# A change to a kernel

A Trainium2 kernel in raw Bass. Each change is traced through the code before it is run; then its result is given, and at the end why.

## The inputs

From the reference program:

~~~python
kernel_name = 'mk_sandwich_d1_jaxref_r4_c8e2fa'
_drawn_inputs = setup_inputs
def setup_inputs(seed: int=0):
    np.random.seed(seed)
    _w = jnp.asarray
    def _L0_attn_setup():
        import jax, jax.numpy as jnp
        import numpy as np
        B, N, D = (2, 512, 256)
        H = 16
        HD = D // H
        ROPE_BASE = 10000.0
        def _rotate_half(t):
            t = t.reshape(*t.shape[:-1], -1, 2)
            x1, x2 = (t[..., 0], t[..., 1])
            return jnp.stack((-x2, x1), axis=-1).reshape(*t.shape[:-2], -1)
        def _apply_rope(t, cos, sin):
            return t * cos + _rotate_half(t) * sin
        key = jax.random.key(seed)
        ks = jax.random.split(key, 5)
        s = 0.02
        return {'x': jax.random.normal(ks[0], (B, N, D), dtype=jnp.float32), 'qkv_w': jax.random.normal(ks[1], (3 * D, D), dtype=jnp.float32) * s, 'qkv_b': jax.random.normal(ks[2], (3 * D,), dtype=jnp.float32) * s, 'proj_w': jax.random.normal(ks[3], (D, D), dtype=jnp.float32) * s, 'proj_b': jax.random.normal(ks[4], (D,), dtype=jnp.float32) * s}
    _L0_attn_in = _L0_attn_setup()
    def _L0_ffn_setup():
        import jax, jax.numpy as jnp
        import numpy as np
        D_MODEL, D_FF, RANK = (256, 1024, 64)
        B, S = (4, 1024)
        key = jax.random.key(seed)
        ks = jax.random.split(key, 7)
        return {'x': jax.random.normal(ks[0], (B, S, D_MODEL), dtype=jnp.float32), 'U1': jax.random.normal(ks[1], (D_MODEL, RANK), dtype=jnp.float32) * 0.02, 'V1': jax.random.normal(ks[2], (RANK, D_FF), dtype=jnp.float32) * 0.02, 'b1': jnp.zeros((D_FF,), dtype=jnp.float32), 'U2': jax.random.normal(ks[3], (D_FF, RANK), dtype=jnp.float32) * 0.02, 'V2': jax.random.normal(ks[4], (RANK, D_MODEL), dtype=jnp.float32) * 0.02, 'b2': jnp.zeros((D_MODEL,), dtype=jnp.float32)}
    _L0_ffn_in = _L0_ffn_setup()
    _d = {'L0_attn_x': _L0_attn_in['x'], 'L0_attn_qkv_w': _L0_attn_in['qkv_w'], 'L0_attn_qkv_b': _L0_attn_in['qkv_b'], 'L0_attn_proj_w': _L0_attn_in['proj_w'], 'L0_attn_proj_b': _L0_attn_in['proj_b'], 'L0_ffn_U1': _L0_ffn_in['U1'], 'L0_ffn_V1': _L0_ffn_in['V1'], 'L0_ffn_b1': _L0_ffn_in['b1'], 'L0_ffn_U2': _L0_ffn_in['U2'], 'L0_ffn_V2': _L0_ffn_in['V2'], 'L0_ffn_b2': _L0_ffn_in['b2']}
    _x0 = _d['L0_attn_x']
    _d['L0_attn_x'] = jax.random.normal(jax.random.fold_in(jax.random.key(seed), 1), (8, 1024, 256), dtype=_x0.dtype)
    del _x0
    return _d
def setup_inputs(seed=0):
    import zlib
    import numpy as np
    out = dict(_drawn_inputs(seed))
    spreads = {'L0_ffn_b1': (0.0, 0.1), 'L0_ffn_b2': (0.0, 0.1)}
    factors = {'L0_ffn_U1': 3.368, 'L0_ffn_V1': 3.797}
    for name, (base, spread) in spreads.items():
        noise = np.random.default_rng([zlib.crc32(name.encode()), seed]).standard_normal(out[name].shape)
        drawn = base * np.exp(spread * noise) if base else spread * noise
        out[name] = jnp.asarray(drawn.astype(out[name].dtype))
    for name, factor in factors.items():
        out[name] = (out[name] * factor).astype(out[name].dtype)
    return out
~~~

## The kernel

This version passes the check below. Parts that the changes do not touch are left out, as marked.

~~~python
import numpy as np
import concourse.bass as bass
from concourse import mybir
from contextlib import ExitStack
class Sig:
    def __init__(self, handle):
        self.h, self.n = handle, 0
    def now(self):
        return self, self.n
class Line:
    def __init__(self):
        self.steps, self.seen = [], {}
    def wait(self, *events):
        for e in events:
            if e is None:
                continue
            sig, value = e
            if value > self.seen.get(id(sig), 0):
                self.seen[id(sig)] = value
                self.steps.append((None, sig, value))
    def do(self, fn, sig=None, inc=1):
        self.steps.append((fn, sig, inc))
        if sig is None:
            return None
        sig.n += inc
        return sig, sig.n
    def run(self, eng):
        for fn, sig, value in self.steps:
            if fn is None:
                eng.wait_ge(sig.h, value)
            else:
                ins = fn(eng)
                if sig is not None:
                    ins.then_inc(sig.h, value)
def block_kernel(nc, x, w_qkv, b_qk, b_v, w_proj, b_proj, u1, v1, b1, u2, v2, b2,
                 tab_cos, tab_sin, tri, eye, out):
    fp32, bf16, fp32r = mybir.dt.float32, mybir.dt.bfloat16, mybir.dt.float32r
    ALU, ACT, AX = mybir.AluOpType, mybir.ActivationFunctionType, mybir.AxisListType
    NB, NT, D, FF, RK = 8, 1024, 256, 1024, 64
    NG = 4 * NB
    TERMS_Q, TERMS_K = (0, 0, 0, 1, 1, 2), (0, 1, 2, 0, 1, 0)
    EPS = 1e-5
    SLOTS = 12
    LAG = 3
    LEAD = 15
    LOAD = 21
    WIDTHS = [(0, 0), (0, 1), (0, 2), (0, 3)] + [(1, j) for j in range(8)]
# ... lines 48 to 53 stand in the diff
    mid_rows = mid.rearrange("(c t p) d -> c p t d", p=128, t=4)
    out_rows = out.rearrange("b (c t p) d -> (b c) p t d", p=128, t=4)
    with ExitStack() as ctx:
        used = []
        def sem(name):
            used.append(Sig(ctx.enter_context(nc.semaphore(name))))
            return used[-1]
        with ExitStack() as mem:
            def sb(name, shape, dt=fp32):
                return mem.enter_context(nc.sbuf_tensor(name, shape, dt))
            XH = sb("XH", [128, 4, D])
            XT = sb("XT", [128, 2, NT])
            EO = sb("EO", [128, 4, 512])
            TA = sb("TA", [128, 2, 512])
            TB = sb("TB", [128, 2, 512])
            PARTS = sb("PARTS", [128, 3, 4, 512], bf16)
            WQ = sb("WQ", [128, 2, 768])
            COS = sb("COS", [128, NT])
            SIN = sb("SIN", [128, NT])
            X = [sb("X0", [128, 8, D]), None, sb("X2", [128, 8, D])]
            QK = [None] * 3
            for i in (2, 0, 1):
                QK[i] = sb(f"QK{i}", [99, 2, 4, NT], bf16)
            PB = [sb(f"PB{i}", [128, 4, 512]) for i in range(4)]
            V = [sb(f"V{i}", [128, 8, 16, 17]) for i in range(2)]
            BQ = sb("BQ", [128, 4])
            BQS = sb("BQS", [128, 4])
            BV = sb("BV", [128, 2])
            BVW = sb("BVW", [128, 2, 128])
            TRI = sb("TRI", [128, 512])
# ... lines 84 to 89 left out
            M = [sb(f"M{i}", [128, 4, 8]) for i in range(2)]
            MB = [sb(f"MB{i}", [128, 4, 4]) for i in range(2)]
            NR = sb("NR", [128, 32])
            NS = [sb(f"NS{i}", [128, 96], bf16) for i in range(2)]
            NSROW = [sb(f"NSROW{i}", [96, 128], bf16) for i in range(2)]
            X[1] = sb("X1", [128, 8, D])
            OT = [sb(f"OT{i}", [128, 512]) for i in range(1)]
            AT = sb("AT", [128, 8, D])
            ATT = sb("ATT", [128, 2, 512])
            YS = [sb(f"Y{i}", [128, 4, D]) for i in range(2)]
            WP = sb("WP", [128, 2, D])
            BP = sb("BP", [128, D])
            IDF = sb("IDF", [128, 128])
            HALF = sb("HALF", [128, 4])
# ... lines 104 to 106 left out
        NP = NB
        def sb(name, shape, dt=fp32):
            return ctx.enter_context(nc.sbuf_tensor(name, shape, dt))
# ... lines 110 to 116 left out
        B2 = sb("F_B2", [128, D])
# ... lines 118 to 125 left out
        FXH = [sb(f"F_XH{i}", [128, 4, D]) for i in range(4)]
        V1S = FXH[3][:, :, :].rearrange("p a d -> p (a d)")
        X1 = [sb(f"F_X{i}", [128, 2, 4, D]) for i in range(3)]
        H = [sb("F_H0", [128, 2, 8, 512])]
        YF = [[sb(f"F_Y{n}{i}", [128, 8] + w) for n, w in (("ST", [6]), ("MV", [2]), ("VE", []), ("RS", []), ("NM", []))]
              for i in range(2)]
        H += [sb("F_H1", [128, 2, 8, 512])]
        X1 += [sb(f"F_X{i}", [128, 2, 4, D]) for i in (3, 4)]
        FQ = [sb(f"F_Q{i}", [128, 512]) for i in range(2)]
        FY = [sb(f"F_Y{i}", [128, 2, 4, D]) for i in range(2)]
        MX = [ctx.enter_context(nc.psum_tensor(f"MX{i}", [128, 512], fp32)) for i in range(3)]
        SS = [ctx.enter_context(nc.psum_tensor(f"SS{i}", [128, 512], fp32)) for i in range(3)]
        PV = ctx.enter_context(nc.psum_tensor("PV", [128, 512], fp32))
        MI = ctx.enter_context(nc.psum_tensor("MI", [128, 512], fp32))
        TP, PP, QP = MX
# ... lines 141 to 146 stand in the diff
        s_ln = sem("s_ln")
        s_pow = sem("s_pow")
        s_xh = sem("s_xhat")
        s_mi = sem("s_misc_pe")
# ... lines 151 to 159 stand in the diff
        s_mc = sem("s_max_chain")
        s_st = sem("s_score_pe")
        s_ex = sem("s_exp")
        s_sel = sem("s_select")
        s_pv = sem("s_pv")
        s_ot = sem("s_out_copy")
        s_y = sem("s_y")
        s_yn = sem("s_ynorm")
        s_pw2 = sem("s_pow2")
        s_res = sem("s_residual")
# ... lines 170 to 203 stand in the diff
                e1 = dve.do(lambda e, j=j: e.bn_stats(stat[:, j, :], src(j)), sig)
            return e1
        def deviation(stats, free, stat, mv, ve, rs, sig, s_pw):
            dve.wait(stats)
            for j in range(4):
                e1 = dve.do(lambda e, j=j: e.bn_aggr(mv[:, j, :], stat[:, j, :]), sig)
            dve.wait(e1)
            e2 = dve.do(lambda e: e.tensor_scalar(ve[:, :], mv[:, :, 1], EPS, None, ALU.add), sig)
            dve.wait(free)
            pool.wait(e2, free)
            return pool.do(lambda e: e.tensor_tensor(rs[:, :], ve[:, :], HALF[:, :], ALU.pow), s_pw)
        v_done = {}
        part_done = {}
        load_done = {}
        xt_free = {}
        def prep(b):
            xb = X[b % 3]
            cell = {}
# ... lines 222 to 228 stand in the diff
                    cell["pow"] = deviation(cell["st"], ev.get("xh"), ST, MV, VE, RS, s_ln, s_pow)
                def rows(j0):
                    def start():
                        if j0 == 0:
                            dve.wait(cell["pow"])
                            cell["nm"] = dve.do(lambda e: e.scalar_tensor_tensor(
                                out=NM[:, :], in0=MV[:, :, 0], scalar=-1.0, in1=RS[:, :],
                                op0=ALU.mult, op1=ALU.mult), s_ln)
                        act.wait(cell["nm"], cell.get("xh_free"))
                        for j in (j0, j0 + 1):
                            ev["xh"] = cell["xh"] = act.do(lambda e, j=j: e.activation(
                                XH[:, j, :], xb[:, 4 * c + j, :], ACT.Identity,
                                scale=RS[:, j:j + 1], bias=NM[:, j:j + 1]), s_xh)
                    return start, None
                return stats(0), stats(2), (start, None), rows(0), rows(2)
            def bank():
                n = cell["n"] = cell.get("n", -1) + 1 if b == 0 else 0
                where, key = [(ev, "misc")] + [(ev, ("ss", i)) for i in range(3)] + [(ev["mx"], i) for i in range(3)], n % 7
# ... lines 247 to 250 left out
                held = store[name] if name in (0, 1, 2) else store.get(name)
                return ([MI] + SS + MX)[key], held, freed
            def xt(c, k):
                def start():
                    m, free, _ = cell["bank"] = bank()
                    pe.wait(cell["xh"], free)
                    for j in range(4):
                        fn = (lambda e, j=j: e.transpose(m[:, 128 * j:128 * j + 128],
                                                         XH[:, j, 128 * k:128 * k + 128], IDF[:, :]))
                        cell["xh_free"] = pe.do(fn, s_mi if j == 3 else None)
                def finish():
                    act.wait(cell["xh_free"], v_done.get(b - 1))
                    m, _, freed = cell["bank"]
                    cell["xt", c] = freed(act.do(lambda e: e.activation(
                        XT[:, k, 512 * c:512 * c + 512], m[:, :], ACT.Copy), s_mia))
                return start, finish
# ... lines 267 to 273 stand in the diff
                            start=(k == 0), stop=(k == 1)))
                        cell["qk"] = pe.do(fn, s_mi if k == 1 else None)
                def finish():
                    act.wait(cell["qk"], ev.get(("eo", m // 2)))
                    m_, _, freed = cell["bank"]
                    cell["eo", m] = freed(act.do(lambda e: e.activation(
                        EO[:, m, :], m_[:, :], ACT.Identity, bias=BQS[:, m:m + 1],
                        scale=0.25 if m < 2 else 1.0), s_mia))
# ... lines 282 to 317 stand in the diff
                            lambda e: e.tensor_tensor(part(2), pair, part(1), ALU.subtract), sig)
                    else:
                        sp.wait(cell["c", p], load_done.get(4 * (b - 2) + 3), ev.get(("parts", p)))
                        for s in range(3):
                            for a in range(2):
                                dst = split[b % 2, s, p, :, 8 * a:8 * a + 8, 512 * c:512 * c + 512]
                                ev["parts", p] = part_done[b, p, c] = dma(
                                    dst.rearrange("h f t -> h f t"), PARTS[:, s, 2 * p + a, :], s_out[p])
                return start, None
            def values(j0):
                def start():
                    m_, free, _ = cell["bank"] = bank()
                    pe.wait(cell["xt", 0], cell["xt", 1], free)
                    for j in (j0, j0 + 1):
                        for k in range(2):
                            fn = (lambda e, j=j, k=k: e.matmul(
                                m_[:, 256 * (j - j0):256 * (j - j0) + 256], XT[:, k, 128 * j:128 * j + 128],
                                WQ[:, k, 512:768], start=(k == 0), stop=(k == 1)))
                            cell["v"] = pe.do(fn, s_mi if (j, k) == (j0 + 1, 1) else None)
                    if j0 == 6:
                        v_done[b] = cell["v"]
                def finish():
                    act.wait(cell["v"], ev.get(("pv", b - 2)))
                    m_, _, freed = cell["bank"]
                    ev["v", b] = freed(act.do(lambda e: e.activation(
                        V[b % 2][:, j0:j0 + 2, :, 0:16],
                        m_[:, :].rearrange("p (j h d) -> p j h d", j=2, h=16), ACT.Copy), s_mia))
                return start, finish
            def start_load():
                if b >= 2:
                    sp.wait(ev.get(("res", b - 3)))
                    dma(xb[:, :, :], x_rows[b], s_x[b % 3])
                cell["x"] = s_x[b % 3].now()
            load = (start_load, None)
            l0, l1 = ln(0), ln(1)
            at = [(0, 1, l0[0]), (0, 3, l0[1]), (1, 1, l0[2]), (3, 1, l0[3]), (4, 1, l0[4]), (5, 0, xt(0, 0)),
                  (4, 3, l1[0]), (5, 1, l1[1]), (5, 3, l1[2]), (6, 0, xt(0, 1)), (7, 1, l1[3]), (8, 1, l1[4])]
            for c in range(2):
                z = 17 * c
                at += [(z + 7, 0, qk(c, 0)), (z + 8, 0, qk(c, 1)), (z + 10, 0, qk(c, 2)), (z + 11, 0, qk(c, 3))]
                at += [(z + 9 + n, 1, rope(c, 0, n)) for n in range(3)]
                at += [(z + 13 + n, 1, rope(c, 1, n)) for n in range(3)]
                at += [(z + 13, 3, parts(c, 0, 0)), (z + 17, 3, parts(c, 1, 0)), (z + 16, 1, parts(c, 0, 1)),
                       (z + 18, 1, parts(c, 1, 1)), (z + 18, 3, parts(c, 0, 2)), (z + 19, 1, parts(c, 0, 3)),
                       (z + 20, 3, parts(c, 1, 2)), (z + 21, 1, parts(c, 1, 3)), (z + 21, 3, parts(c, 0, 4)),
# ... lines 363 to 394 stand in the diff
            acc = MB[g % 2][:, h, t - 4:t - 3] if part else M[g % 2][:, h, t:t + 1]
            if diag:
                ev["mx"][i] = max_ev[g] = dve.do(lambda e: e.tensor_tensor_reduce(
                    MX[i][:, 0:n], MX[i][:, 0:n], TRI[:, 512 - n:512], 1.0, -3.0e38, ALU.add, ALU.max, acc), s_mv)
            else:
                ev["mx"][i] = max_ev[g] = dve.do(lambda e: e.tensor_reduce(acc, MX[i][:, 0:n], AX.X, ALU.max), s_mv)
        def chain(g):
            m, mb, ns, row = M[g % 2], MB[g % 2], NS[g % 2], NSROW[g % 2]
            cell = {}
            flat = m[:, :, :].rearrange("p h t -> p (h t)")
            def start():
                dve.wait(max_ev[g], ev.get(("ns", g - 2)))
                e1 = dve.do(lambda e: e.tensor_tensor(m[:, :, 4:8], m[:, :, 4:8], mb[:, :, :], ALU.max), s_mc)
                dve.wait(e1)
                e1 = dve.do(lambda e: e.tensor_scalar(ns[:, 0:32], flat, -1.0, None, ALU.mult), s_mc)
                dve.wait(e1)
                e1 = ev["chain", g] = dve.do(lambda e: e.scalar_tensor_tensor(
                    out=NR[:, :], in0=flat, scalar=-1.0, in1=ns[:, 0:32], op0=ALU.mult, op1=ALU.subtract), s_mc)
# ... lines 413 to 415 left out
                cell["ns"] = dve.do(lambda e: e.tensor_tensor(ns[:, 64:96], NR[:, :], ns[:, 32:64], ALU.subtract), s_mc)
            def turn():
                pe.wait(cell["ns"], ev["misc"])
                cell["t"] = ev["ns", g] = pe.do(lambda e: e.transpose(
                    MI[0:96, 0:64].bitcast(bf16), ns[:, :], IDB[:, :]), s_mi)
            def finish():
                act.wait(cell["t"], shift_done.get(g - 2))
                ev["misc"] = e1 = act.do(lambda e: e.activation(row[:, :], MI[0:96, 0:64].bitcast(bf16), ACT.Copy), s_mia)
                sp.wait(e1, ev.get(("qk", g - 3)))
                for s in range(3):
                    shift_done[g] = dma(QK[g % 3][96 + s:97 + s, 0, :, :].rearrange("a h (t p) -> a (h t) p", p=128),
                                        row[32 * s:32 * s + 32, :], s_sh[g % 3])
            return (start, None), (turn, finish)
        st_count = [0]
        def score(g, s, h):
            c, j = WIDTHS[s]
            r, off = QK[g % 3], max(0, 128 * (j - 4 * c))
# ... lines 433 to 435 left out
            buf = PB[(SLOTS * g + s) % 4]
            pe.wait(shift_done[g], load_done[g], ev.get(("ss", i)))
# ... lines 438 to 440 left out
            if s == SLOTS - 1:
                ev["qk", g] = e1
            act.wait(e1, ev["pb"][(SLOTS * g + s) % 4])
# ... lines 444 to 452 left out
        def product(g, s):
# ... lines 454 to 456 left out
            k = (SLOTS * g + s) % 4
            buf, b = PB[k], g // 4
            pe.wait(ev["p", g, s], ev["v", b], ev.get("pvbank"), s_pv0.now())
# ... lines 460 to 464 left out
            if s == SLOTS - 1 and g % 4 == 3:
                ev["pv", b] = e1
            if j == 4 * c + 3:
# ... lines 468 to 470 left out
                act.wait(e1, ev.get(("ot", n - 1)))
                e2 = ev["pvbank"] = act.do(lambda e: e.activation(o[:, :], PV[:, :], ACT.Copy), s_ot)
                def start():
                    pe.wait(e2, ev["misc"])
                    for q in range(4):
                        ev["ot", n] = pe.do(lambda e, q=q: e.transpose(
                            MI[:, 128 * q:128 * q + 128], o[:, 128 * q:128 * q + 128], IDF[:, :]),
                            s_mi if q == 3 else None)
                def finish():
                    v4 = MI[:, :].rearrange("p (q h d) -> p q h d", q=4, h=4)
                    dve.wait(ev["ot", n], ev.get(("att", c)))
                    e3 = dve.do(lambda e: e.reciprocal(RC[:, :, :].unsqueeze(3), v4[:, :, :, 16:17]), s_y)
                    dve.wait(e3)
                    h0 = 64 * (g % 4)
                    ev["misc"] = ev["at", b, c] = dve.do(lambda e: e.tensor_tensor(
                        AT[:, 4 * c:4 * c + 4, h0:h0 + 64].rearrange("p q (h d) -> p q h d", h=4),
                        v4[:, :, :, 0:16], RC[:, :, :].unsqueeze(3).to_broadcast([128, 4, 4, 16]), ALU.mult), s_y)
                return start, finish
            return None
        def post(b, c):
            cell = {}
            Y = YS[c]
            ST2, MV2, VE2, RS2, NM2 = YSTAT[c]
            def turn(k):
                def start():
                    pe.wait(ev["at", b, c], ev["misc"])
                    for q in range(4):
                        cell["t"] = pe.do(lambda e, q=q: e.transpose(
                            MI[:, 128 * q:128 * q + 128], AT[:, 4 * c + q, 128 * k:128 * k + 128], IDF[:, :]),
                            s_mi if q == 3 else None)
                    ev["att", c] = cell["t"]
                def finish():
                    act.wait(cell["t"], ev.get("attfree"))
                    ev["misc"] = cell["att"] = act.do(lambda e: e.activation(ATT[:, k, :], MI[:, :], ACT.Copy), s_mia)
                return start, finish
            def proj(q0):
                def start():
                    pe.wait(cell["att"], ev["misc"])
# ... lines 509 to 515 left out
                def finish():
                    dve.wait(cell["p"], ev.get(("yfree", c)))
                    for q in (q0, q0 + 1):
                        ev["misc"] = cell["y"] = dve.do(lambda e, q=q: e.tensor_tensor(
                            Y[:, q, :], MI[:, 256 * (q - q0):256 * (q - q0) + 256], BP[:, :], ALU.add), s_y)
# ... lines 521 to 528 left out
            def rows(j0):
                def start():
                    if j0 == 0:
                        dve.wait(cell["pow"])
                        cell["nm"] = dve.do(lambda e: e.scalar_tensor_tensor(
                            out=NM2[:, :], in0=MV2[:, :, 0], scalar=-1.0, in1=RS2[:, :],
                            op0=ALU.mult, op1=ALU.mult), s_y)
                    act.wait(cell["nm"])
                    for j in (j0, j0 + 1):
                        ev["yn", c] = cell["y"] = act.do(lambda e, j=j: e.activation(
                            Y[:, j, :], Y[:, j, :], ACT.Identity,
                            scale=RS2[:, j:j + 1], bias=NM2[:, j:j + 1]), s_yn)
                return start, None
            def residual(j0):
                def start():
# ... lines 544 to 546 left out
                    if j0 == 2:
                        sp.wait(ev["res", b], ev.get(("yfree", c)))
# ... lines 549 to 555 left out
        f_w, f_c = sem("f_weights"), sem("f_consts")
        f_x = [sem(f"f_x{i}") for i in range(5)]
        f_ln, f_pow, f_xh, f_t, f_xt = sem("f_ln"), sem("f_pow"), sem("f_xhat"), sem("f_turn"), sem("f_xt")
        f_u1, f_r, f_s, f_v1, f_g = sem("f_u1"), sem("f_round"), sem("f_rest"), sem("f_v1"), sem("f_gelu")
        f_u2, f_q, f_v2, f_y, f_yn = sem("f_u2"), sem("f_q"), sem("f_v2"), sem("f_y"), sem("f_ynorm")
        f_p2, f_res, f_resv, f_ya = sem("f_pow2"), sem("f_residual"), sem("f_residual_dve"), sem("f_ynorm_act")
        f_o = [sem(f"f_out{i}") for i in range(2)]
        x_ev = {}
        def load_x(i):
            sp.wait(ev["mid", i, 0], ev["mid", i, 1])
# ... lines 566 to 569 left out
        def front(i, a):
# ... lines 571 to 573 left out
            def s0():
# ... lines 575 to 583 left out
                cell["pow"] = pool.do(lambda e: e.tensor_tensor(FRS[:, :], FVE[:, :], FHALF[:, 0:4], ALU.pow), f_pow)
            def s1():
# ... lines 586 to 589 left out
                dve.wait(e1, fe.get(("t", n - 4)))
# ... lines 591 to 593 left out
            def turn(k):
                def f():
                    pe.wait(cell["xh"], fe.get("xt"))
# ... lines 597 to 600 left out
                    act.wait(fe["t"], fe.get("u1"))
                    fe["xt"] = act.do(lambda e: e.activation(FXT[:, k, :], TP[:, :], ACT.Copy), f_xt)
                return f
            def s4():
                pe.wait(fe["xt"], fe.get("pp"))
# ... lines 606 to 609 left out
                dve.wait(fe["u1"], fe.get(("v1", n - 4)))
# ... lines 611 to 616 left out
        def up(i, a, f):
# ... lines 618 to 621 left out
            pe.wait(fe["p", n], fe.get(("g", m)))
# ... lines 623 to 625 left out
            act.wait(e1, fe.get(("u2", i - 2)))
            fe["g", m] = fe["h", i, f] = act.do(lambda e: e.activation(
                H[i % 2][:, a, f, :], GP[m][:, :], ACT.Gelu_apprx_tanh, bias=B1[:, f:f + 1]), f_g)
        def down(i, f):
            pe.wait(fe["h", i, f], fe.get("q"))
# ... lines 631 to 634 left out
            if f == 7:
                fe["u2", i] = e1
                act.wait(e1, fe.get(("v2", i - 2)))
                fe["q"] = fe["q", i] = act.do(lambda e: e.activation(FQ[i % 2][:, :], QP[:, :], ACT.Copy), f_q)
        def back(i):
# ... lines 640 to 643 left out
            def rows(j):
                def f():
                    pe.wait(fe["q", i], fe.get(("yp", j % 2)))
                    e1 = fe["v2", i] = pe.do(lambda e: e.matmul(
                        YP[j % 2][:, :], FQ[i % 2][:, 128 * j:128 * j + 128], V2[:, :], start=True, stop=True), f_v2)
                    dve.wait(e1, fe.get(("o", i - 2)))
                    e1 = fe["yp", j % 2] = dve.do(lambda e: e.tensor_tensor(
                        y[:, :, j, :], YP[j % 2][:, :].rearrange("p (a d) -> p a d", a=2),
                        B2[:, :].unsqueeze(1).to_broadcast([128, 2, D]), ALU.add), f_y)
                    dve.wait(e1)
                    for a in range(2):
                        cell["s"] = dve.do(lambda e, a=a: e.bn_stats(ST2[:, 4 * a + j, :], y[:, a, j, :]), f_yn)
                return f
            def spread(js):
                def f():
                    n = len(js)
                    def part(buf):
                        return buf[:, :].rearrange("p (a j) -> p a j", a=2)[:, :, js[0]:js[0] + n]
# ... lines 662 to 678 left out
            def norm(js, a):
                line = act if i == NP - 1 and a == 0 else dve
                adder = dve if i == NP - 1 and a == 0 else pool
                def f():
                    cell.pop("shifts", lambda: None)()
                    line.wait(cell["nm"])
# ... lines 685 to 699 left out
                    sp.wait(e3)
# ... lines 701 to 704 left out
            if i < NP - 1:
                js = halves[0]
                return [rows(0), rows(1), rows(2), rows(3), spread(js), norm(js, 0), norm(js, 1)]
            first, second = halves
            return [rows(0), rows(1), spread(first), rows(2), norm(first, 1), norm(first, 0), rows(3),
                    spread(second), norm(second, 1), norm(second, 0)]
        def forward():
            sp.wait(*before(1))
# ... lines 713 to 715 left out
            for a in range(2):
                dma(V1S[64 * a:64 * a + 64, :], v1, f_w)
            x_ev[0] = load_x(0)
            dma(FIDF[:, :], eye, f_w)
            for a in range(2):
                dma(U1[:, :, 64 * a:64 * a + 64], u1.rearrange("(k p) n -> p k n", p=128), f_w)
            dma(B1[:, :], b1, f_w)
            dma(U2[:, :, :], u2.rearrange("(f p) n -> p f n", p=128), f_w)
            dma(B2[:, :], b2.partition_broadcast(128), f_w)
            sp.wait(e_c)
            for a in range(2):
                e_w = dma(V2[64 * a:64 * a + 64, 256 * a:256 * a + 256], v2, f_w)
# ... lines 728 to 730 left out
            for line in (pe, dve, act, pool):
                line.wait(*before(1))
# ... lines 733 to 735 left out
            e1 = dve.do(lambda e: e.tensor_tensor(V1B[:, :], V1S[:, :], V1A[:, :].bitcast(fp32), ALU.subtract), f_c)
            for line in (pe, act, pool):
                line.wait(e_w, e1)
# ... lines 739 to 749 left out
            for line in (pe, act):
                line.wait(*before(1))
            nothing = [lambda: None]
            for i in range(NP):
                if i == 1:
                    for line in (pe, dve, act, pool, sp):
                        line.wait(*before(1))
                    x_ev[3] = load_x(3)
                    x_ev[4] = load_x(4)
                f = {a: fronts.get((i + 1, a), ([], nothing * 3))[1] for a in range(2)}
                n = [fronts.get(p, (nothing * 2, []))[0] for p in ((i + 2, 0), (i + 1, 1))]
# ... lines 761 to 778 left out
        per = 4 * SLOTS
        jobs, early = {}, {}
        def plan(t, h, unit):
            jobs.setdefault((t, h), []).append(unit)
        for b in range(NB):
            load, units = prep(b)
            if b < 2:
                load()
            else:
                early[per * (b - 1) - 24] = load
            if b == 0:
                first = [u for _, _, u in sorted(units, key=lambda u: u[:2])]
            else:
                for t, h, u in units:
                    plan(per * (b - 1) - 20 + t, h, u)
            for c in range(2):
                for t, h, u in post(b, c):
                    plan(t, h, u)
        pending = []
        def finish():
            while pending:
                f = pending.pop()
                if f:
                    f()
        def run(unit):
            finish()
            unit[0]()
            pending.append(unit[1])
# ... lines 807 to 813 stand in the diff
        def before(slots):
            return snaps[-1 - slots]
        for t in range(-20, last):
            if t == -20:
                for tt in sorted(k for k in loads if k < t):
                    load_group(loads.pop(tt))
            if t in early:
                early[t]()
            if t in loads:
                load_group(loads.pop(t))
            g, s = divmod(t, SLOTS)
            gm, sm = divmod(t + LEAD, SLOTS)
            gp, sp_ = divmod(t - LAG, SLOTS)
            busy, maxing, multiplying = 0 <= g < NG, 0 <= gm < NG, 0 <= gp < NG
            snaps.append([s.now() for s in signals])
            after = None
            for h in range(4):
# ... lines 831 to 840 left out
                if h == 1 and multiplying:
                    after = product(gp, sp_)
                    if after:
                        plan(t + 1, 2, after)
            if maxing and sm == SLOTS - 1:
                a, bb = chain(gm)
                a[0]()
                plan(t + 1, 2, bb)
        finish()
        assert not jobs
        for _ in forwards:
            pass
        sp.wait(s_mid[0].now(), s_mid[1].now(), f_o[0].now(), f_o[1].now())
        with nc.Block() as block:
            block.sync(sp.run)
# ... lines 856 to 859 left out
def kernel(**inputs):
# ... lines 861 to 864 left out
    H, HD, N = 16, 16, 1024
# ... lines 866 to 868 left out
    rows = pairs(w[0:256]) + pairs(w[256:512]) + [w[512:768]]
# ... lines 870 to 872 left out
    tri = np.zeros((128, 512), np.float32)
    tri[:, 384:] = np.where(np.arange(128)[None, :] > np.arange(128)[:, None], np.float32(-3.0e38), np.float32(0))
    given = {
        "x": a["L0_attn_x"],
        "w_qkv": np.concatenate(rows, 0).T,
        "b_qk": np.concatenate(cols, 1),
        "b_v": bias[512:768].reshape(2, 128).T,
        "w_proj": a["L0_attn_proj_w"].T,
# ... lines 881 to 887 left out
        "tab_cos": np.tile(np.cos(angle).T.astype(np.float32), (H, 1)),
        "tab_sin": np.tile(np.sin(angle).T.astype(np.float32), (H, 1)),
        "tri": tri,
        "eye": np.eye(128, dtype=np.float32),
    }
    arrays, args = {}, []
    for name, v in given.items():
        v = np.ascontiguousarray(v)
        arrays[name] = v
        args.append(nc.dram_tensor(name, v.shape, mybir.dt.from_np(v.dtype), kind="ExternalInput").ap())
# ... lines 898 to 901 left out
~~~

## The check

Each version is built for the chip and then run in the instruction-level simulator with its race detector on. The run must end, and the outputs must be finite and agree with the reference within bounds. A version can fail by a data race, a semaphore race, a deadlock, NaN or inf, wrong values, a read of memory that it has not written, or a refusal by the build. The simulator fills memory that was never written with NaN and refuses most reads of bytes that still belong to an earlier tile.

## Change 1, to the kernel above

~~~diff
--- before.py
+++ after.py
@@ -48,6 +48,7 @@
     MAXES = [(3, 0), (4, 0), (2, 0), (5, 0), (0, 0), (4, 1), (1, 0), (6, 0), (6, 1), (5, 1), (7, 0), (7, 1)]
     STEPS = {(358, 1), (373, 0)} | {(374 + n // 2, 2 * (n % 2)) for n in range(13)} | {
         (t, h) for t in range(386, 400) for h in range(4)}
+    FIRST = [(t, 0) for t in range(4)] + [m for m in MAXES if m[0] >= 4]
     split = nc.dram_tensor("split_parts", (2, 3, 2, 16, 16, NT), bf16, kind="Internal").ap()
     mid = nc.dram_tensor("block_mid", (NB * NT, D), fp32, kind="Internal").ap()
     x_rows = x.rearrange("b (t p) d -> b p t d", p=128)
@@ -141,6 +142,7 @@
         GP, YP = SS, [PV, MI]
         pe, dve, act, pool, sp = (Line() for _ in range(5))
         s_wt = sem("s_weights")
+        s_wq, s_tab, s_wp, s_x0, s_ones = sem("s_w_qkv"), sem("s_tables"), sem("s_w_proj"), sem("s_x_first"), sem("s_ones")
         s_x = [sem(f"s_x{i}") for i in range(3)]
         s_cst = sem("s_consts")
         s_pv0 = sem("s_pv_zero")
@@ -151,9 +153,10 @@
         s_mia = sem("s_misc_act")
         s_miv = sem("s_misc_dve")
         s_rope, s_rope0 = sem("s_rope"), sem("s_rope0")
-        s_cast = sem("s_cast")
+        s_cast, s_cast0 = sem("s_cast"), sem("s_cast0")
         s_out = [sem(f"s_parts{i}") for i in range(2)]
         s_ld = [sem(f"s_load{i}") for i in range(3)]
+        s_ld0 = sem("s_load_first")
         s_sh = [sem(f"s_shift{i}") for i in range(3)]
         s_mx = sem("s_max_pe")
         s_mv = sem("s_max_dve")
@@ -170,34 +173,33 @@
         s_mid = [sem(f"s_mid{i}") for i in range(2)]
         def dma(dst, src, sig):
             return sp.do(lambda e: e.dma_start(dst, src), sig, 16)
-        dma(X[0][:, :, :], x_rows[0], s_x[0])
-        for dst, src in ((IDF[:, :], eye), (WQ[:, :, :], w_qkv.rearrange("(k p) n -> p k n", p=128)),
-                         (BQ[:, :], b_qk), (COS[:, :], tab_cos), (SIN[:, :], tab_sin),
-                         (BV[:, :], b_v), (TRI[:, :], tri),
-                         (WP[:, :, :], w_proj.rearrange("(k p) n -> p k n", p=128)),
+        x_first = []
+        for dst, src in ((IDF[:, :], eye), (BQ[:, :], b_qk)):
+            ev_eye = dma(dst, src, s_wt)
+        x_first.append(dma(X[0][:, 0:4, :], x_rows[0][:, 0:4, :], s_x0))
+        ev_wq = dma(WQ[:, :, :], w_qkv.rearrange("(k p) n -> p k n", p=128), s_wq)
+        x_first.append(dma(X[0][:, 4:8, :], x_rows[0][:, 4:8, :], s_x[0]))
+        for dst, src in ((COS[:, :], tab_cos), (SIN[:, :], tab_sin)):
+            ev_tab = dma(dst, src, s_tab)
+        for dst, src in ((TRI[:, :], tri), (BV[:, :], b_v), (WP[:, :, :], w_proj.rearrange("(k p) n -> p k n", p=128)),
                          (BP[:, :], b_proj.partition_broadcast(128))):
-            ev_w = dma(dst, src, s_wt)
-        dma(X[1][:, :, :], x_rows[1], s_x[1])
-        dve.do(lambda e: e.memset(HALF[:, :], -0.5), s_cst)
-        for q in QK:
-            dve.do(lambda e, q=q: e.memset(q[96:99, 1, :, :], 1.0), s_cst)
+            ev_w = dma(dst, src, s_wp)
+        ev_half = dve.do(lambda e: e.memset(HALF[:, :], -0.5), s_cst)
+        ev_one = dve.do(lambda e: e.memset(QK[0][96:99, 1, 0:1, :], 1.0), s_cst)
+        pool.wait(ev_half)
         for v in V:
             dve.do(lambda e, v=v: e.memset(v[:, :, :, 16:17], 1.0), s_cst)
         dve.do(lambda e: e.memset(PV[:, :], 0.0), s_pv0)
-        dve.wait(ev_w)
+        dve.wait(ev_eye)
         dve.do(lambda e: e.tensor_copy(IDB[:, :], IDF[:, :]), s_cst)
         dve.do(lambda e: e.tensor_scalar(BQS[:, 0:2], BQ[:, 0:2], 0.25, None, ALU.mult), s_cst)
-        dve.do(lambda e: e.tensor_copy(BQS[:, 2:4], BQ[:, 2:4]), s_cst)
-        e1 = dve.do(lambda e: e.tensor_copy(BVW[:, :, :], BV[:, :].unsqueeze(2).to_broadcast([128, 2, 128])), s_cst)
-        pe.wait(e1, ev_w)
-        for k in range(2):
-            e1 = pe.do(lambda e, k=k: e.matmul(MI[:, 0:D], BVW[:, k, :], WP[:, k, :],
-                                               start=(k == 0), stop=(k == 1)), s_mi if k else None)
-        dve.wait(e1)
-        dve.do(lambda e: e.tensor_tensor(BP[:, :], MI[:, 0:D], BP[:, :], ALU.add), s_cst)
-        ev_c = s_cst.now()
-        for line in (pe, act, pool, sp):
-            line.wait(ev_w, ev_c)
+        ev_c = dve.do(lambda e: e.tensor_copy(BQS[:, 2:4], BQ[:, 2:4]), s_cst)
+        act.wait(ev_c)
+        pe.wait(ev_eye, ev_c)
+        sp.wait(ev_one)
+        for q, h0 in zip(QK, (1, 0, 0)):
+            ev_ones = dma(q[96:99, 1, h0:4, :], QK[0][96:99, 1, 0:1, :].to_broadcast([3, 4 - h0, NT]), s_ones)
+        dma(X[1][:, :, :], x_rows[1], s_x[1])
         ev = {"misc": None,  "mx": [None] * 3, "pb": [None] * 4, "pair": 0}
         def statistics(stat, src, sig, j0):
             for j in (j0, j0 + 1):
@@ -222,7 +224,7 @@
             def ln(c):
                 def stats(j0):
                     def start():
-                        dve.wait(cell["x"])
+                        dve.wait(x_first[c] if b == 0 else cell["x"])
                         cell["st"] = statistics(ST, lambda j: xb[:, 4 * c + j, :], s_ln, j0)
                     return start, None
                 def start():
@@ -267,7 +269,7 @@
             def qk(c, m):
                 def start():
                     m_, free, _ = cell["bank"] = bank()
-                    pe.wait(cell["xt", c], free)
+                    pe.wait(cell["xt", c], ev_wq, free)
                     for k in range(2):
                         fn = (lambda e, k=k: e.matmul(
                             m_[:, :], WQ[:, k, 128 * m:128 * m + 128], XT[:, k, 512 * c:512 * c + 512],
@@ -282,36 +284,47 @@
                 return start, finish
             def bc(tab, c):
                 return tab[:, 512 * c:512 * c + 512].unsqueeze(1).to_broadcast([128, 2, 512])
+            def helper(c, p):
+                if b == 0 and c != p:
+                    return pool, s_rope, (TA, TB)
+                if b == 0:
+                    return dve, s_rope0, [Y[:, :, :].rearrange("p a d -> p (a d)").rearrange("p (a t) -> p a t", a=2) for Y in YS]
+                return pool, s_rope, (TA, TB)
             def rope(c, p, n):
                 pair = EO[:, 2 * p:2 * p + 2, :]
-                line, sig = (dve, s_rope0) if b == 0 and p == 0 else (pool, s_rope)
+                line, sig, (ta, tb) = helper(c, p)
                 def start():
                     if n == 0:
-                        line.wait(cell["eo", 2 * p], cell["eo", 2 * p + 1], ev.get("rope"))
-                        cell["r"] = line.do(lambda e: e.tensor_tensor(TA[:, :, :], pair, bc(COS, c), ALU.mult), sig)
+                        line.wait(cell["eo", 2 * p], cell["eo", 2 * p + 1], ev.get(("rope", sig)), ev_tab)
+                        cell["r"] = line.do(lambda e: e.tensor_tensor(ta[:, :, :], pair, bc(COS, c), ALU.mult), sig)
                     elif n == 1:
-                        cell["r"] = line.do(lambda e: e.tensor_tensor(TB[:, :, :], pair, bc(SIN, c), ALU.mult), sig)
+                        cell["r"] = line.do(lambda e: e.tensor_tensor(tb[:, :, :], pair, bc(SIN, c), ALU.mult), sig)
                     elif n == 2:
                         line.wait(cell["r"])
-                        line.do(lambda e: e.tensor_tensor(EO[:, 2 * p, :], TA[:, 0, :], TB[:, 1, :], ALU.subtract), sig)
-                        ev["rope"] = cell["rr", p] = line.do(lambda e: e.tensor_tensor(
-                            EO[:, 2 * p + 1, :], TA[:, 1, :], TB[:, 0, :], ALU.add), sig)
+                        line.do(lambda e: e.tensor_tensor(EO[:, 2 * p, :], ta[:, 0, :], tb[:, 1, :], ALU.subtract), sig)
+                        ev["rope", sig] = cell["rr", p] = line.do(lambda e: e.tensor_tensor(
+                            EO[:, 2 * p + 1, :], ta[:, 1, :], tb[:, 0, :], ALU.add), sig)
                 return start, None
             def parts(c, p, n):
                 pair = EO[:, 2 * p:2 * p + 2, :]
                 def part(s):
                     return PARTS[:, s, 2 * p:2 * p + 2, :]
-                line, sig = (dve, s_rope0) if b == 0 and p == 0 else (pool, s_rope)
+                line, sig, _ = helper(c, p)
+                casts = act if b == 0 and line is pool else dve
+                def cast(dst):
+                    if casts is act:
+                        return act.do(lambda e: e.activation(dst, pair, ACT.Copy), s_cast0)
+                    return dve.do(lambda e: e.tensor_copy(dst, pair), s_cast)
                 def start():
                     if n == 0:
-                        dve.wait(cell["rr", p], ev.get(("parts", p)))
-                        cell["c", p] = dve.do(lambda e: e.tensor_copy(part(0), pair), s_cast)
+                        casts.wait(cell["rr", p], ev.get(("parts", p)))
+                        cell["c", p] = cast(part(0))
                     elif n == 1:
                         line.wait(cell["c", p])
                         cell["c", p] = line.do(lambda e: e.tensor_tensor(pair, pair, part(0), ALU.subtract), sig)
                     elif n == 2:
-                        dve.wait(cell["c", p])
-                        cell["c", p] = dve.do(lambda e: e.tensor_copy(part(1), pair), s_cast)
+                        casts.wait(cell["c", p])
+                        cell["c", p] = cast(part(1))
                     elif n == 3:
                         line.wait(cell["c", p])
                         ev["eo", p] = cell["c", p] = line.do(
@@ -363,32 +376,46 @@
                        (z + 23, 3, parts(c, 1, 4))]
             at += [(13, 0, xt(1, 0)), (14, 0, xt(1, 1))]
             at += [(30 + j, 0, values(j)) for j in (0, 2, 4, 6)]
+            if b == 0:
+                at = [(0, l0[0]), (1, l0[1]), (2, l0[2]), (3, l0[3]), (4, l0[4]), (5, xt(0, 0)), (6, xt(0, 1)),
+                      (7, l1[0]), (8, l1[1]), (9, l1[2]), (10, qk(0, 2)), (11, l1[3]), (12, qk(0, 3)), (13, l1[4]),
+                      (14, qk(0, 0)), (15, rope(0, 1, 0)), (16, rope(0, 1, 1)), (17, rope(0, 1, 2)), (18, qk(0, 1)),
+                      (19, xt(1, 0)), (20, rope(0, 0, 0)), (21, rope(0, 0, 1)), (22, rope(0, 0, 2)), (23, xt(1, 1)),
+                      (24, parts(0, 0, 0)), (25, parts(0, 0, 1)), (26, parts(0, 0, 2)), (27, parts(0, 0, 3)),
+                      (28, parts(0, 0, 4)), (29, parts(0, 1, 0)), (30, parts(0, 1, 1)), (31, parts(0, 1, 2)),
+                      (32, parts(0, 1, 3)), (33, parts(0, 1, 4)), (34, (lambda: load_group(0, 0), None)),
+                      (35, qk(1, 0)), (36, qk(1, 1)), (37, values(0)), (38, qk(1, 2)), (39, qk(1, 3)),
+                      (40, rope(1, 0, 0)), (41, rope(1, 0, 1)), (42, rope(1, 0, 2)), (43, values(2)),
+                      (44, rope(1, 1, 0)), (45, rope(1, 1, 1)), (46, rope(1, 1, 2)),
+                      (47, parts(1, 1, 0)), (48, parts(1, 1, 1)), (49, parts(1, 1, 2)), (50, parts(1, 1, 3)),
+                      (51, parts(1, 1, 4)), (52, values(4)), (53, parts(1, 0, 0)), (54, parts(1, 0, 1)),
+                      (55, parts(1, 0, 2)), (56, parts(1, 0, 3)), (57, parts(1, 0, 4)), (58, values(6)),
+                      (59, (lambda: load_group(0, 1), None))]
+                return load[0], [(n, 0, u) for n, u in at]
             return load[0], at
-        def load_group(g):
+        def load_group(g, c=None):
             b, slot = g // 4, g % 3
             h0 = 4 * (g % 4)
-            sp.wait(*(part_done[b, p, c] for p in range(2) for c in range(2)), ev.get(("qk", g - 3)))
+            cs = range(2) if c is None else (c,)
+            span = slice(0, NT) if c is None else slice(512 * c, 512 * c + 512)
+            sp.wait(*(part_done[b, p, i] for p in range(2) for i in cs), ev.get(("qk", g - 3)))
             r = QK[slot]
-            def rows(which, row, s0, n, same):
-                src = split[b % 2, s0, which, h0:h0 + 4, :, :].rearrange("h f t -> f h t")
-                for i in range(n):
-                    if not same:
-                        src = split[b % 2, s0 + i, which, h0:h0 + 4, :, :].rearrange("h f t -> f h t")
-                    dma(r[row + 16 * i:row + 16 * i + 16, which, :, :], src, s_ld[slot])
+            sig = s_ld0 if c == 0 else s_ld[slot]
             for t in range(6):
-                rows(0, 16 * t, TERMS_Q[t], 1, True)
-                rows(1, 16 * t, TERMS_K[t], 1, True)
-            load_done[g] = s_ld[slot].now()
+                for which, terms in ((0, TERMS_Q), (1, TERMS_K)):
+                    src = split[b % 2, terms[t], which, h0:h0 + 4, :, span].rearrange("h f t -> f h t")
+                    dma(r[16 * t:16 * t + 16, which, :, span], src, sig)
+            load_done[g, c] = load_done[g] = sig.now()
         max_ev = {}
         shift_done = {}
         def max_piece(g, s, h):
-            t, part = MAXES[s]
+            t, part = (MAXES if g else FIRST)[s]
             r = QK[g % 3]
             i = (48 * g + 4 * s + h) % 3
             k0 = 512 * part if t >= 4 else 0
             n = 512 if (t >= 4 and part == 0) else 128 * (t % 4 + 1)
             diag = t < 4 or part == 1
-            pe.wait(load_done[g], ev["mx"][i])
+            pe.wait(load_done[g, 0] if g == 0 and t < 4 else load_done[g], ev["mx"][i])
             e1 = pe.do(lambda e: e.matmul(MX[i][:, 0:n], r[0:96, 0, h, 128 * t:128 * t + 128],
                                           r[0:96, 1, h, k0:k0 + n], start=True, stop=True), s_mx)
             dve.wait(e1, ev.get(("chain", g - 2)))
@@ -807,7 +834,20 @@
         for u in first:
             run(u)
         finish()
-        loads = {SLOTS * g - LOAD: g for g in range(NG)}
+        pe.wait(ev_ones)
+        dve.wait(ev_w)
+        ev_bvw = dve.do(lambda e: e.tensor_copy(BVW[:, :, :], BV[:, :].unsqueeze(2).to_broadcast([128, 2, 128])), s_cst)
+        def fold():
+            pe.wait(ev_bvw, ev_w, ev["misc"])
+            for k in range(2):
+                fold_done[0] = pe.do(lambda e, k=k: e.matmul(MI[:, 0:D], BVW[:, k, :], WP[:, k, :],
+                                                             start=(k == 0), stop=(k == 1)), s_mi if k else None)
+        def folded():
+            dve.wait(fold_done[0])
+            ev["misc"] = dve.do(lambda e: e.tensor_tensor(BP[:, :], MI[:, 0:D], BP[:, :], ALU.add), s_cst)
+        fold_done = [None]
+        plan(20, 2, (fold, folded))
+        loads = {SLOTS * g - LOAD: g for g in range(1, NG)}
         last = max(t for t, _ in jobs) + 1
         snaps, forwards = [], forward()
         end = SLOTS * NG
~~~

### Trace

1. The diff, hunk by hunk.
- `FIRST`: a new order of max pieces for group 0.
- New semaphores `s_wq`, `s_tab`, `s_wp`, `s_x0`, `s_ones`, `s_cast0`, `s_ld0`.
- Prologue: loads split over several semaphores, `X[0]` in two halves. The ones rows of `QK` now come from one memset and three SBUF-to-SBUF DMAs. The `BVW`/`BP` fold and the wait `line.wait(ev_w, ev_c)` on pe, act, pool, sp are removed.
- `stats`: b == 0 waits `x_first[c]`.
- `qk`: adds `ev_wq`.
- `helper`, `rope`, `parts`: for b == 0, c == p runs on dve with `YS` as scratch; c != p runs on pool with `TA`/`TB` and casts on act.
- New unit order for b == 0, with `load_group(0, 0)` and `load_group(0, 1)` inside it.
- `load_group`: column span, `s_ld0` for c == 0.
- `max_piece`: `FIRST`, and `load_done[0, 0]` for t < 4.
- Tail: `pe.wait(ev_ones)`, `dve.wait(ev_w)`, `BVW` copy, fold planned at (20, 2), `loads` from g = 1.

2. The ones DMAs. `ev_one` is the memset of `QK[0][96:99, 1, 0:1, :]`, `s_cst` = 2, and sp waits it. `QK` is the list [QK0, QK1, QK2], so `zip(QK, (1, 0, 0))` gives:
- QK0: destination heads 1:4, shape [3, 3, 1024], source `to_broadcast([3, 3, NT])`.
- QK1 and QK2: heads 0:4, shape [3, 4, 1024].
Does a DMA overwrite its own source? The source is head 0 of QK0 and the QK0 destination starts at head 1, so they are disjoint. Is the repeated source legal? The Trainium skill, "DMA: Bandwidth & Descriptors", allows a source that repeats and forbids only a destination element named twice. Partitions come from dim 0, the last dim is a contiguous 2048-byte run, and both sides are bf16, so no cast is asked of sp. `s_ones` ends at 48 and `pe.wait(ev_ones)` asks for 48, the full count. The shift rows write index 0 of dim 1, the ones index 1. Closed by `sp.wait(ev_one)` and `pe.wait(ev_ones)`.

3. DMA semaphores, partial or full waits?
- `s_wt`: two DMAs, `ev_eye` = 32. `s_tab`: `ev_tab` = 32. `s_wp`: four DMAs, `ev_w` = 64. `s_wq`, `s_x0`: 16 each.
- `s_x[0]`: 16 from the second half, then 32 at b = 3, issued after `sp.wait(ev.get(("res", 0)))`.
- `s_x[1]`: issued in the prologue before `prep(1)` samples `now()` = 16.
- `s_ld0`: 12 DMAs, 192. `s_ld[0]`: 192 at unit 59; group 3 adds to it after `ev["qk", 0]`.
Each wait names a total with no later DMA in flight.

4. Waits lost with the removed barrier.
- `HALF` on pool: `pool.wait(ev_half)`.
- `IDF`, `IDB` on pe: `pe.wait(ev_eye, ev_c)`. `s_cst` runs HALF 1, one 2, V 3 and 4, IDB 5, BQS 6 and 7, so `ev_c` = 7.
- `BQS` on act: `act.wait(ev_c)`.
- The V ones column read by pe: counts 3 and 4 lie below 7.
- `WQ` in `qk`: `ev_wq`. `WQ[:, k, 512:768]` in `values`: first at unit 37 on pe, after `qk(0, 2)` at unit 10 waited `ev_wq`.
- `COS`, `SIN`: `ev_tab` at n == 0 on each line.
- `TRI` on dve: `dve.wait(ev_w)` stands before the main loop and thus before the first `max_piece`.
- `WP` in `proj` (lines left out): pe waits `ev_w` in `fold` at t = 20.
None stays open.

5. The fold. `BVW` copy follows `dve.wait(ev_w)`. `fold` waits `ev_bvw`, `ev_w`, `ev["misc"]` before writing `MI`. `folded` waits the k = 1 matmul, which carries `s_mi`, and sets `ev["misc"]`. `run` calls `finish()` first, so `folded` is recorded before the next unit. Is `BP` read before it is folded? `post(0, c)` needs `ev["at", 0, c]` of group 3, t ≥ 36, and pe waits `ev["misc"]` values on `s_cst` or later links of that chain. The printed `ev["misc"]` chain orders the read after `folded`.

6. `EO` and `PARTS` for b == 0.
- (c=0, p=1) pool: `eo 2`, `eo 3` from units 10 and 12 are finished before unit 15 starts. (0, 0) dve: `eo 0`, `eo 1` finished by the start of units 15 and 19, rope at 20.
- `qk(1, 0..1)` finish waits `ev["eo", 0]` from unit 27; `qk(1, 2..3)` waits `ev["eo", 1]` from unit 32.
- Casts for c = 1 wait `ev["parts", p]`, the six DMAs of c = 0 on `s_out[p]`, 96.
- `cell["r"]` is written and consumed in three consecutive units each time.
- Pool operands `TA`, `TB`, `EO`, `PARTS` are SBUF; the act cast reads SBUF fp32 and writes bf16.

7. Scratch reuse. Key `("rope", sig)`: dve (1, 1) at unit 44 waits `ev["rope", s_rope0]` from unit 22; pool (1, 0) at unit 40 waits the one from unit 17; b = 1 waits the one from unit 42. `YS[i]` is [128, 4, 256], 1024 values, viewed as [128, 2, 512], written at n = 0, 1 before n = 2 reads. Does `post(0, c)` overwrite `Y` unordered against those reads? Unit 46 increments `s_rope0`; dve waits `cell["rr", 1]` at unit 47 (casts is dve there), which retires both reads before any later dve write of `Y`.

8. `XT` and the PSUM rotation. `xt(1, k)` writes columns 512:1024 while `qk(0, m)` reads 0:512, disjoint. `values(0)` at unit 37 needs `cell["xt", 0]` and `cell["xt", 1]`, set by units 6 and 23 finishing. `bank()` is called 4 + 8 + 4 = 16 times as before, each finish recorded before the next start. Unit 34 does not call it. Lines 247 to 250 are left out.

9. Split load of group 0. `load_group(0, 0)` waits `part_done[0, 0, 0]` and `part_done[0, 1, 0]` (units 28, 33) and reads `split` columns 0:512; c = 1 stores write 512:1024. `sig = s_ld0 if c == 0`: `None == 0` is false, so whole groups keep `s_ld[slot]`. With `FIRST`, t = 0..3 read queries up to column 512 and keys `0:n`, n ≤ 512, all in the first half, under `load_done[0, 0]`. From s = 4, t ≥ 4 waits `load_done[0]`, now (`s_ld[0]`, 192); pe has already seen `s_ld0`. `FIRST` holds 4 + 8 = 12 pieces, the same set as `MAXES`. `score` waits on the same pe line later.

10. Other users of `load_done`. `load_done.get(4 * (b - 2) + 3)` has key −5 or −1 for b < 2, absent. For b = 2, the stores into `split[0]` wait group 3 only; sp issued load 3 after `ev["qk", 0]`, which follows both group 0 waits on pe. `loads` starts at 12 − 21 = −9, so the `t == -20` loop is empty.

11. Cycles. sp order: prologue, stores 28 and 33, load 34, stores 51 and 57, load 59. `X[1]` sits behind `sp.wait(ev_one)`, met by the second dve instruction. Every wait names an event recorded earlier in program order, so no cycle forms. No SBUF or PSUM tensor is added.

12. Weighing. No fault was found in the printed lines. The riskiest new accesses are the broadcast DMA out of `QK[0]`, ordered by `sp.wait(ev_one)` and `pe.wait(ev_ones)`, and the half load of group 0, closed by `pe.wait(load_done[g, 0] if g == 0 and t < 4 else load_done[g], ...)`. The version is expected to pass.

Verdict before the run: it passes the check (chance of passing: 72 in 100).

### Result

The version passed the check.

## Why change 1 passed

A near version failed with a data race:

~~~text
RaceCondition: Serialization hazard (Pool instruction with Q7 core 0 writing SBUF partitions 96-111 then Pool instruction with Q7 core 6 writing SBUF partitions 96-111): the earlier instruction is Pool instruction #7 and engine Pool is only synchronized with Pool instructions through #4 when the current instruction issues; two Q7 cores both reading, or both writing, the same 16 SBUF partitions at the same time can corrupt data and hang the Pool engine (seen on trn2 hardware). Make the Pool engine wait for the earlier instruction's completion before it issues the current one.
Earlier instruction:
[cut]
~~~

From that version to this one:

~~~diff
--- before.py
+++ after.py
@@ -185,8 +185,6 @@
                          (BP[:, :], b_proj.partition_broadcast(128))):
             ev_w = dma(dst, src, s_wp)
-        dma(X[1][:, :, :], x_rows[1], s_x[1])
         ev_half = dve.do(lambda e: e.memset(HALF[:, :], -0.5), s_cst)
-        for q in QK:
-            ev_ones = pool.do(lambda e, q=q: e.memset(q[96:99, 1, :, :], 1.0), s_ones)
+        ev_one = dve.do(lambda e: e.memset(QK[0][96:99, 1, 0:1, :], 1.0), s_cst)
         pool.wait(ev_half)
         for v in V:
@@ -199,4 +197,8 @@
         act.wait(ev_c)
         pe.wait(ev_eye, ev_c)
+        sp.wait(ev_one)
+        for q, h0 in zip(QK, (1, 0, 0)):
+            ev_ones = dma(q[96:99, 1, h0:4, :], QK[0][96:99, 1, 0:1, :].to_broadcast([3, 4 - h0, NT]), s_ones)
+        dma(X[1][:, :, :], x_rows[1], s_x[1])
         ev = {"misc": None,  "mx": [None] * 3, "pb": [None] * 4, "pair": 0}
         def statistics(stat, src, sig, j0):
~~~

The place most exposed was the fill of the ones rows `[96:99, 1, :, :]` of the three `QK` tiles. The near version filled them with three `pool` memsets and no wait for their completion, `ev_ones`, after them on the pool line; `pool.wait(ev_half)` waits only for a `dve` memset. The message reports Pool instruction #7 writing partitions 96-111 through Q7 core 0, then a later Pool write there through core 6, with Pool synchronized only through #4. The text is cut. The earlier write is one of the three-partition memsets, the only Pool instructions that the repair removes; the later one is likely the `ALU.pow` of `deviation`, which comes before any rope unit in the pool line's order.

The deciding rule comes from the message: two Q7 cores writing the same 16 partitions need a completion wait. The Trainium skill, "GPSIMD Engine Reference", says consecutive Pool instructions are no barrier between cores.

This version takes the fill off pool: `dve` memsets `QK[0][96:99, 1, 0:1, :]`, `sp.wait(ev_one)` orders three broadcast DMAs, `h0` = 1 keeps `QK[0]`'s destination off the source, and `pe.wait(ev_ones)` takes the full 48. The printed pool instructions that remain span 128 partitions. The kernel above was protected the same way, by memsets on `dve`. Behaviour on the chip: not run.

The trace in hindsight. Step 2 decided it: source and destination disjoint, `sp.wait(ev_one)`, `pe.wait(ev_ones)` at 48. Step 6's "`eo 0`, `eo 1` finished by the start of units 15 and 19" holds, and so does step 8's "set by units 6 and 23 finishing"; recounts of 32, 64, 96, 192, 7, 16 and −9 agree. The trace did not examine core assignment on pool, the near version's fault, since this version's fill avoids pool. Step 4 (`WP` in `proj`), step 5 (`post` timing), step 8 (`bank`) and step 9 (`score`) rested partly on left-out lines; the pass settles them for the simulator, as it does the build's acceptance of the broadcast source.

To carry over. When a constant fill of a few partitions is moved to another engine, check whether it lands on GPSIMD beside other GPSIMD writes to the same partitions with no completion wait between them. For a broadcast DMA fill, check that source and destination are disjoint and that readers wait the full count.
